# A change to a kernel

A Trainium2 kernel in raw Bass. Each change is traced through the code before it is run; then its result is given, and at the end why.

## The inputs

From the reference program:

~~~python
kernel_name = 'mk_vit_tower_d2_tok_img256_r4_8f6474'
~~~

The reference program's inputs, by name, type and shape:

~~~text
x: float32 [128, 1, 64, 1000]
L0_tok_weight: float32 [1600, 64]
L0_tok_bias: float32 [64]
L0_attn_Wq: float32 [64, 64]
L0_attn_Wk: float32 [64, 64]
L0_attn_Wv: float32 [64, 64]
L0_attn_Wo: float32 [64, 64]
L0_ffn_router_w1: float32 [64, 32]
L0_ffn_router_b1: float32 [32]
L0_ffn_router_w2: float32 [32, 6]
L0_ffn_router_b2: float32 [6]
L0_ffn_expert_w1: float32 [6, 64, 64]
L0_ffn_expert_b1: float32 [6, 64]
L0_ffn_expert_w2: float32 [6, 64, 64]
L0_ffn_expert_b2: float32 [6, 64]
L0_ffn_expert_w3: float32 [6, 64, 64]
L0_ffn_expert_b3: float32 [6, 64]
L1_attn_Wq_comp: float32 [64, 64]
L1_attn_Wkv_comp: float32 [64, 64]
L1_attn_Wqc: float32 [64, 48]
L1_attn_Wqr: float32 [64, 16]
L1_attn_Wkc: float32 [64, 48]
L1_attn_Wkr: float32 [64, 16]
L1_attn_Wv: float32 [64, 64]
L1_ffn_router_w: float32 [8, 64]
L1_ffn_w1: float32 [8, 64, 64]
L1_ffn_b1: float32 [8, 64]
L1_ffn_w2: float32 [8, 64, 64]
L1_ffn_b2: float32 [8, 64]
~~~

## The kernel

This version passes the check below. Parts that the changes do not touch are left out, as marked.

~~~python
from contextlib import ExitStack
import concourse.bass as bass
import numpy as np
from concourse import mybir
F32 = mybir.dt.float32
F32R = mybir.dt.float32r
BF16 = mybir.dt.bfloat16
ALU = mybir.AluOpType
ACT = mybir.ActivationFunctionType
AX_X = mybir.AxisListType.X
B = 128
R = 64
T = 1000
PW, SW = 25, 12
L = (T - PW) // SW + 1
D = 64
G = 8
NG = B // G
NPAIR = G // 2
HALF = NPAIR * L
E0, E1 = 6, 8
EP = 8
RH = 32
# ... lines 24 to 31 stand in the diff
MULTIPLY_IN, SCALE_IN = (2, 3), (4, 5)
RING = 3
AHEAD = 3
def constants():
    l = np.arange(L)
    count = np.maximum(l, 1).astype(np.float32)
    relu_mask = (l[:, None] <= l[None, :]).astype(np.float32) / count[None, :]
    causal_bias = np.where(l[None, :] <= l[:, None], 0.0, -BIG).astype(np.float32)
    half = (D - ROPE0) // 2
    theta = (np.float32(1.0) / np.power(np.float32(10000.0), np.arange(half, dtype=np.float32) / np.float32(half))).astype(np.float32)
    angle = (np.arange(L, dtype=np.float32)[:, None] * theta[None, :]).astype(np.float32)
    cos, sin = np.cos(angle).astype(np.float32), np.sin(angle).astype(np.float32)
    rope = np.zeros((2, 2, 2, D - ROPE0, L), np.float32)
    place = np.zeros((2, 2, 2, D - ROPE0, 2, D), np.float32)
# ... lines 46 to 50 left out
    out = {
        "c_ident": np.eye(128, dtype=np.float32),
        "c_relu_mask": relu_mask,
        "c_causal_bias": causal_bias,
        "c_rope": rope.reshape(128, L),
# ... lines 56 to 70 stand in the diff
    for g in range(first, NG):
        step(g)
def exists(g):
    return 0 <= g < NG
def wait(eng, sem, value):
    if value > 0:
        eng.wait_ge(sem, value)
def go(program, stops=-1):
    while stops and next(program, program) is not program:
        stops -= 1
class Chain:
    def __init__(self, eng, sem):
        self.eng, self.sem, self.k = eng, sem, 0
    def mark(self, ins):
        ins.then_inc(self.sem, 1)
# ... lines 86 to 89 left out
    def __call__(self, ins):
        self.mark(ins)
# ... lines 92 to 100 left out
def build(nc, A, out):
    with ExitStack() as ctx:
        def sb(name, shape, dt=F32):
            return ctx.enter_context(nc.sbuf_tensor(name, shape, dt))
        psum = ctx.enter_context(nc.psum_tensor("bank", [128, 8, 512], F32))
# ... lines 106 to 113 left out
        ident16 = sb("ident16", [128, 128], BF16)
        def sem(name):
            return ctx.enter_context(nc.semaphore(name))
        attn = [relu_weights(nc, A, sb, sem, ident), rope_weights(nc, A, sb, sem, ident)]
        moe = [moe_weights(nc, A, sb, sem, layer) for layer in (0, 1)]
# ... lines 119 to 123 left out
        with ExitStack() as inner:
            P = stage_patches(nc, A, inner, sem, banks, h, stats, ident, ident16, attn, moe, norm[0])
        Z = zeroed_tiles(sb, sem)
        R = stage_relu_attention(nc, ctx, sem, psum, h, stats, ident, attn, norm[0], norm[1], Z, P, moe[0])
        with ExitStack() as inner:
            M = stage_moe(nc, inner, sem, psum, h, stats, ident, ident16, 0, moe[0], norm[1], norm[2], Z, R, None, moe[1])
            S = stage_rope_attention(nc, inner, sem, psum, h, stats, ident, attn[1], norm[2], norm[3], Z, M)
        with ExitStack() as inner:
            N = stage_moe(nc, inner, sem, psum, h, stats, ident, ident16, 1, moe[1], norm[3], None, Z, S, out, None)
# ... lines 133 to 231 left out
                go(n, 1)
                go(s)
                go(n)
def zeroed_tiles(sb, sem):
# ... lines 236 to 244 stand in the diff
    def sb(name, shape, dt=F32):
        return stack.enter_context(nc.sbuf_tensor(name, shape, dt))
    def sem(name):
        return new_sem(name)
    x = A["x"].rearrange("(k s) o r t -> (s o r) k t", s=2)
    image = [sb(f"image{p}", [128, NPAIR, T]) for p in range(3)]
    cols = [sb(f"cols{p}", [128, SW, UNIT // 2, NBLOCK]) for p in (0, 1)]
    weight = sb("tok_weight", [128, PW, D])
    bias = sb("tok_bias", [128, 1])
    fm = [[sb(f"tok_fm{p}{s}", [128, HALF]) for s in (0, 1)] for p in (0, 1)]
# ... lines 255 to 264 left out
    w = A["L0_tok_weight"].rearrange("(r c) d -> r c d", c=PW)
    b1 = A["L0_tok_bias"].rearrange("(d a) -> d a", a=1)
    def sync(sp):
        def load(g):
            for q in (0, 1):
                sp.dma_start(image[g % 3][:, 2 * q:2 * q + 2, :], x[:, NPAIR * g + 2 * q:NPAIR * g + 2 * q + 2, :]).then_inc(loaded[g % 3][q], 16)
# ... lines 271 to 277 left out
        for W in moe:
            W.load(sp)
    def gpsimd(pool):
        for W in (*attn, *moe):
# ... lines 282 to 284 left out
    def scalar(act):
        for s in (0, 1):
            act.dma_start(weight[s * R:(s + 1) * R, :, :], w).then_inc(weights, 16)
        for s in (0, 1):
            act.dma_start(bias[s * D:(s + 1) * D, :], b1).then_inc(consts, 16)
        act.dma_start(ident[:], A["c_ident"]).then_inc(consts, 16)
        act.wait_ge(consts, 3 * 16)
        for u in range(NU):
# ... lines 293 to 295 left out
            for s in (0, 1):
                act.activation(fm[u % 2][s][:], sum_bank[u % 2][s][:, 0:HALF], ACT.Gelu, bias=bias[:]).then_inc(activated, 1)
# ... lines 298 to 347 left out
    def vector(dve):
        scale = following.scale(dve, 0)
        def part(g, q):
# ... lines 351 to 357 left out
        def store(u):
            dve.wait_ge(turned, u + 1)
            for s in (0, 1):
                ins = dve.tensor_copy(h[:, UNIT * u + s:UNIT * u + UNIT:2, :], turn_bank[s][0:L, :].rearrange("p (b d) -> p b d", d=D))
            ins.then_inc(stored, 1)
        def statistics(g):
            dve.wait_ge(stored, g // 2 + 1)
            for b in range(G):
                ins = dve.bn_stats(slot(stats, g, b), slot(h, g, b))
            ins.then_inc(following.counted, 1)
# ... lines 368 to 370 left out
        dve.tensor_copy(ident16[:], ident[:]).then_inc(own, 1)
# ... lines 372 to 394 left out
class LayerNorm:
# ... lines 396 to 405 left out
    def mark(self, ins):
        self.k += 1
        ins.then_inc(self.own, 1)
    def link(self, dve, ins):
        self.mark(ins)
        dve.wait_ge(self.own, self.k)
    def scale(self, dve, part):
        first, end = ((0,) + self.ends)[part:part + 2]
        cols = slice(G * first, G * end)
# ... lines 415 to 438 left out
        dve.scalar_tensor_tensor(self.rstd[:, cols], q, 1.5 * 0.375, d, ALU.add, ALU.mult).then_inc(self.scaled, 1)
    def count(self, dve, g):
        for b in range(G):
            ins = dve.bn_stats(slot(self.stats, g, b), slot(self.h, g, b))
        ins.then_inc(self.counted, 1)
    def rows(self, g):
        return self.xn[g % 3][:].rearrange("p (b d) -> p b d", d=D)
    def normalise(self, pool, g):
# ... lines 447 to 449 left out
        pool.tensor_tensor(self.centred[:], slots(self.h, g), mean.broadcast_to([L, G, D]), ALU.subtract).then_inc(self.shifted, 1)
        pool.wait_ge(self.shifted, g + 1)
        if self.halves:
            pool.tensor_tensor(self.rows(g).rearrange("p (j s) d -> p s j d", s=2), self.centred[:].rearrange("p (s j) d -> p s j d", s=2),
                               self.rstd[:, G * g:G * g + G].rearrange("p (s j) -> p s j", s=2).unsqueeze(3).broadcast_to([L, 2, NPAIR, D]),
                               ALU.mult).then_inc(self.normed, 1)
        else:
            pool.tensor_tensor(self.rows(g), self.centred[:], rstd.broadcast_to([L, G, D]), ALU.mult).then_inc(self.normed, 1)
def relu_weights(nc, A, sb, sem, ident):
    W = Tiles()
    raw = sb("ra_raw", [D, 4, D])
    wo_t = sb("ra_wo_t", [D, D])
    W.qk = sb("ra_w_qk", [128, 128])
    W.vo = sb("ra_w_vo", [128, 128])
    W.mask = sb("ra_mask", [L, L])
# ... lines 465 to 468 left out
    def load(eng):
        for i, n in enumerate(("L0_attn_Wq", "L0_attn_Wk", "L0_attn_Wv", "L0_attn_Wo")):
            eng.dma_start(raw[:, i, :], A[n]).then_inc(loaded, 16)
        eng.dma_start(W.mask[:], A["c_relu_mask"]).then_inc(loaded, 16)
# ... lines 473 to 491 left out
    W.clear, W.load, W.multiply, W.put = clear, load, multiply, place
    W.placed, W.n_placed = placed, 5
    return W
def rope_weights(nc, A, sb, sem, ident):
    W = Tiles()
# ... lines 497 to 499 left out
    W.w = sb("sa_w", [128, 4, 128])
    W.place = sb("sa_place", [128, 128])
    W.rope = sb("sa_rope", [128, L])
    W.bias = sb("sa_bias", [L, L])
# ... lines 504 to 506 left out
    def load(eng):
        for i, n in enumerate(("L1_attn_Wq_comp", "L1_attn_Wkv_comp")):
            eng.dma_start(comp[:, i, :], A[n]).then_inc(loaded, 16)
        for i, n in enumerate(("L1_attn_Wqc", "L1_attn_Wkc")):
            eng.dma_start(heads[:, i, 0:ROPE0], A[n]).then_inc(loaded, 16)
        for i, n in enumerate(("L1_attn_Wqr", "L1_attn_Wkr")):
            eng.dma_start(heads[:, i, ROPE0:D], A[n]).then_inc(loaded, 16)
        eng.dma_start(heads[:, 2, :], A["L1_attn_Wv"]).then_inc(loaded, 16)
        eng.dma_start(W.rope[:], A["c_rope"]).then_inc(loaded, 16)
        eng.dma_start(W.place[:], A["c_place"]).then_inc(loaded, 16)
        eng.dma_start(W.bias[:], A["c_causal_bias"]).then_inc(loaded, 16)
# ... lines 518 to 529 left out
    def place(dve, k, bank):
# ... lines 531 to 535 left out
        for s in (0, 1):
            rows, cols = slice(s * D, (s + 1) * D), slice(s * D, (s + 1) * D)
            for i in (0, 1):
                dve.tensor_copy(W.w[rows, i, s * D:s * D + ROPE0], bank[rows, D * i:D * i + ROPE0]).then_inc(placed, 1)
                for a in (0, 1):
                    at = D * i + (2 * a + s) * (D - ROPE0)
                    dve.tensor_copy(W.w[rows, 2, at:at + D - ROPE0], bank[rows, D * i + ROPE0:D * i + D]).then_inc(placed, 1)
            dve.tensor_copy(W.w[rows, 3, cols], bank[rows, 2 * D:3 * D]).then_inc(placed, 1)
    W.clear, W.load, W.multiply, W.put = clear, load, multiply, place
    W.placed, W.n_placed = placed, 15
    return W
def stage_relu_attention(nc, stack, new_sem, psum, h, stats, ident, weights, mine, following, Z, before, later):
    def sb(name, shape, dt=F32):
        return stack.enter_context(nc.sbuf_tensor(name, shape, dt))
    def sem(name):
        return new_sem("ra_" + name)
    xt = [sb(f"ra_xt{p}", [128, HALF]) for p in (0, 1)]
    q = [sb(f"ra_q{p}", [128, HALF]) for p in (0, 1)]
    W = weights[0]
    x_bank, q_bank, v_bank, o_bank = psum[:, 0, :], psum[:, 1, :], psum[:, 6, :], [psum[:, 7, :], psum[:, 5, :]]
    s_bank = psum[0:L, 2:4, :].rearrange("p s (j c) -> p (s j) c", c=128)[:, :, 0:L]
    normed = mine.normed
    v, pt = Z.v, Z.pt
# ... lines 559 to 565 left out
    weighed = sem("weighed")
    mixed = sem("mixed")
    added = sem("added")
    def gpsimd(pool):
        pool.wait_ge(before.parted, 4 * NU)
# ... lines 571 to 577 stand in the diff
            mine.normalise(pool, f)
        for f in range(AHEAD, NG):
            step(f)
            if f == NG - 2:
# ... lines 582 to 587 left out
    def scalar(act):
        def copy_x(g):
            act.wait_ge(x_turned, g + 1)
            act.activation(xt[g % 2][:], x_bank[:, 0:HALF], ACT.Copy).then_inc(x_ready, 1)
        def copy_qv(g):
            act.wait_ge(q_done, g + 1)
            wait(act, scored, g - 1)
            act.activation(q[g % 2][:], q_bank[:, 0:HALF], ACT.Copy).then_inc(q_ready, 1)
            act.wait_ge(v_done, g + 1)
            wait(act, mixed, g - 2)
            if g == 0:
                act.wait_ge(Z.pool_cleared, 4)
# ... lines 600 to 612 left out
    def tensor(pe):
        def turn(g):
# ... lines 615 to 618 left out
            for j in range(NPAIR):
                mm = pe.transpose(x_bank[:, L * j:L * j + L], mine.rows(g)[:, 2 * j:2 * j + 2, :], ident[0:L, 0:L])
            mm.then_inc(x_turned, 1)
        def project(g):
# ... lines 623 to 627 left out
            pe.matmul(q_bank[:, 0:HALF], W.qk[:], xt[g % 2][:], start=True, stop=True).then_inc(q_done, 1)
            wait(pe, v_ready, g)
            for j in range(NPAIR):
                mm = pe.matmul(v_bank[0:L, 128 * j:128 * j + 128], xt[g % 2][:, L * j:L * j + L], W.vo[:], start=True, stop=True)
            mm.then_inc(v_done, 1)
        def image(b):
            at = 128 * (b % NPAIR) + D * (b // NPAIR)
            return slice(at, at + D)
# ... lines 636 to 650 left out
        def score(g):
# ... lines 652 to 655 left out
            for j in range(NPAIR):
                at = slice(L * j, L * j + L)
                for s in (0, 1):
                    rows = slice(s * D, (s + 1) * D)
# ... lines 660 to 673 left out
    def vector(dve):
        scale_mine, scale_next, scale_more = mine.scale(dve, 2), following.scale(dve, 0), following.scale(dve, 1)
        prepare = later.prepare(dve)
        for i, t in enumerate(pt):
            dve.memset(t[:], 0.0).then_inc(Z.dve_cleared, 1)
        dve.wait_ge(Z.dve_cleared, 2)
        yield
        def add(g):
            dve.wait_ge(mixed, g + 1)
            dve.tensor_tensor(slots(h, g), o_bank[g % 2][0:L, :].rearrange("p (b d) -> p b d", d=D), slots(h, g), ALU.add).then_inc(added, 1)
        def statistics(g):
            dve.wait_ge(added, g + 1)
            for b in range(G):
                ins = dve.bn_stats(slot(stats, g, b), slot(h, g, b))
            ins.then_inc(following.counted, 1)
        def weigh(g):
            dve.wait_ge(scored, g + 1)
            wait(dve, mixed, g - 1)
            dve.scalar_tensor_tensor(
                pt[g % 2][0:L], s_bank, 0.0, W.mask[:].unsqueeze(1).broadcast_to([L, G, L]), ALU.max, ALU.mult).then_inc(weighed, 1)
# ... lines 694 to 717 left out
def stage_rope_attention(nc, stack, new_sem, psum, h, stats, ident, W, mine, following, Z, before):
    def sb(name, shape, dt=F32):
        return stack.enter_context(nc.sbuf_tensor(name, shape, dt))
    def sem(name):
        return new_sem("sa_" + name)
    w, rope, bias = W.w, W.rope, W.bias
    xt = [sb(f"sa_xt{p}", [128, HALF]) for p in (0, 1)]
# ... lines 725 to 741 left out
    r_done = sem("r_done")
# ... lines 743 to 768 left out
    def scalar(act):
        def copy_x(g):
            act.wait_ge(x_turned, g + 1)
            act.activation(xt[g % 2][:], xo_bank[:, 0:HALF], ACT.Copy).then_inc(x_ready, 1)
# ... lines 773 to 812 left out
    def tensor(pe):
# ... lines 814 to 820 left out
        def project(g):
# ... lines 822 to 827 left out
            pe.matmul(rv_bank[:, 0:HALF], w[:, 2, :], x, start=True, stop=True).then_inc(r_done, 1)
        def place(g):
            pe.wait_ge(r_turned, g + 1)
            for i in (0, 1):
                rows = slice(i * D, (i + 1) * D)
# ... lines 833 to 839 left out
        def score(g):
            pe.wait_ge(qk_ready, g + 1)
            wait(pe, biased, g)
            for j in range(NPAIR):
                at = slice(L * j, L * j + L)
                for s in (0, 1):
                    rows = slice(s * D, (s + 1) * D)
# ... lines 847 to 856 left out
        def image(b):
            at = 128 * (b % NPAIR) + D * (b // NPAIR)
# ... lines 859 to 904 left out
    def vector(dve):
        def rope_parts(g):
            dve.wait_ge(r_done, g + 1)
            wait(dve, qk_done, g)
            dve.tensor_tensor(turned[:], rv_bank[:, 0:HALF].rearrange("p (j l) -> p j l", l=L),
                              rope[:].unsqueeze(1).broadcast_to([128, NPAIR, L]), ALU.mult).then_inc(r_turned, 1)
        def mask(g):
            dve.wait_ge(scored, g + 1)
            wait(dve, raised, G * g - G)
            dve.tensor_tensor(masked[g % 2][:], s_bank, bias[:].unsqueeze(1).broadcast_to([L, G, L]), ALU.add).then_inc(biased, 1)
# ... lines 915 to 917 left out
            dve.tensor_scalar(low[g % 2][:], top[:], -SCALE, None, ALU.mult).then_inc(shifted, 1)
        def add(g):
# ... lines 920 to 923 left out
            dve.tensor_tensor(mixed_sb[:], xo_bank[0:L, :].rearrange("p (b d) -> p b d", d=D),
                              share[:].unsqueeze(2).broadcast_to([L, G, D]), ALU.mult).then_inc(scaled, 1)
# ... lines 926 to 931 left out
        def statistics(g):
            dve.wait_ge(added, g + 1)
            for b in range(G):
                ins = dve.bn_stats(slot(stats, g, b), slot(h, g, b))
            ins.then_inc(following.counted, 1)
# ... lines 937 to 968 left out
def moe_weights(nc, A, sb, sem, layer):
    last = layer == 1
    E = E1 if last else E0
    NP = E // 2
    tag = f"m{layer}_"
    W = Tiles()
    W.w1 = sb(tag + "w1", [128, E, D])
    W.b1 = sb(tag + "b1", [128, NP])
    S = 1 if last else 2
# ... lines 978 to 998 stand in the diff
            pool.memset(t[:], 0.0).then_inc(W.cleared, 1)
            pool.wait_ge(W.cleared, i + 1)
    def load(eng):
        def get(dst, src):
            W.n_loads += 1
            eng.dma_start(dst, src).then_inc(W.loaded, 16)
        w_in, b_in = A["L1_ffn_w1" if last else "L0_ffn_expert_w1"], A["L1_ffn_b1" if last else "L0_ffn_expert_b1"]
        w_out, b_out = A["L1_ffn_w2" if last else "L0_ffn_expert_w3"], A["L1_ffn_b2" if last else "L0_ffn_expert_b3"]
        eng.wait_ge(W.cleared, len(zeroed))
        with nc.allow_non_contiguous_dma(reason="small biases"):
            for s in (0, 1):
                get(W.w1[s * D:(s + 1) * D, :, :], w_in.rearrange("e d h -> d e h"))
# ... lines 1011 to 1019 stand in the diff
            for s in (0, 1):
                if last:
                    get(W.wr[s * D:(s + 1) * D, s * EP:s * EP + E], A["L1_ffn_router_w"].rearrange("e d -> d e"))
                else:
                    get(W.wr[s * D:(s + 1) * D, s * RH:(s + 1) * RH], A["L0_ffn_router_w1"])
# ... lines 1025 to 1033 stand in the diff
            nonlocal done
            done += 1
            ins.then_inc(W.prepared, 1)
            dve.wait_ge(W.prepared, done)
        dve.wait_ge(W.loaded, W.n_loads * 16)
        link(dve.tensor_copy(W.sel[:], W.sel_raw[:]))
        yield
        for j in range(3):
            src = W.bo_raw if j == 0 else W.bo_rest
# ... lines 1043 to 1054 stand in the diff
def stage_moe(nc, stack, new_sem, psum, h, stats, ident, ident16, layer, W, mine, following, Z, before, out, later):
    last = layer == 1
    E = E1 if last else E0
    NP = E // 2
    LAST = NP - 1
    FRONT = 4
# ... lines 1061 to 1066 left out
    else:
# ... lines 1068 to 1074 left out
        COUNT = {(0, LAST): NG - 1}
    def pair_of(g, r):
        return g // 2 + 2 if last and r < 2 and g % 2 else (g + 2) // 2 if g % 2 == 0 else (g + 1) // 2
    def sb(name, shape, dt=F32):
        return stack.enter_context(nc.sbuf_tensor(f"m{layer}_{name}", shape, dt))
    def sem(name):
        return new_sem(f"m{layer}_{name}")
    xt = [sb(f"xt{p}", [128, HALF]) for p in range(FRONT + 2)]
    h1 = [sb(f"h1_{n}", [128, 2, HALF]) for n in range(RING)]
    h2 = None if last else [sb(f"h2_{n}", [128, 2, HALF]) for n in range(RING)]
    hm = [sb(f"hm{k}", [128, 2, HALF]) for k in range(NP)]
    osb = sb("osb", [128, HALF])
    unused = sb("unused", [L, 1])
    lg = [sb(f"lg{p}", [L, 2 * G, E]) for p in (0, 1)]
    top = sb("top", [L, 2, G])
    ev, idx = sb("ev", [L, 2 * G, E]), sb("idx", [L, 2 * G, E])
    s1, s2 = sb("s1", [L, 2 * G, E]), sb("s2", [L, 2 * G, E])
    cw, rest = sb("cw", [L, 2 * G, E]), sb("rest", [L, 2 * G, E])
    small = sb("small", [L, 8, 2 * G])
    fin = [sb(f"fin{p}", [L, G, D]) for p in (0, 1)] if last else None
    if last:
        back, front, h1_bank, cb_bank = psum[:, 0, :], psum[:, 1, :], psum[:, 2:4, 0:HALF], psum[:, 6:8, 0:HALF]
        o_banks = [psum[:, 4, 0:HALF], psum[:, 5, 0:HALF]]
    else:
        h1_bank, cb_bank, h2_bank = psum[:, 0:2, 0:HALF], psum[:, 2:4, 0:HALF], psum[:, 6:8, 0:HALF]
        front = back = psum[:, 4, :]
        o_bank = psum[:, 5, :]
    normed = mine.normed
    prepared = W.prepared
# ... lines 1104 to 1109 stand in the diff
    r_ready = sem("r_ready")
    routed = sem("routed")
    lg_read = sem("lg_read")
    exp_a, exp_in, exp_b = sem("exp_a"), sem("exp_in"), sem("exp_b")
# ... lines 1114 to 1138 left out
    def gpsimd(pool):
# ... lines 1140 to 1145 left out
        if following is not None:
# ... lines 1147 to 1149 left out
    def scalar(act):
        def copy_x(f):
# ... lines 1152 to 1155 left out
                wait(act, h1_done, (f - FRONT - 1) * NP)
            act.activation(xt[f % len(xt)][:], turn_bank(f)[:, 0:HALF], ACT.Copy).then_inc(x_ready, 1)
        def router_hidden(f):
            if f == 0:
# ... lines 1160 to 1166 stand in the diff
        def weight_of_second(n):
            act.wait_ge(exp_in, n + 1)
            if last:
                act.activation(small[:, 3, :], small[:, 2, :], ACT.Tanh, scale=-0.5).then_inc(exp_b, 1)
            else:
                act.activation(small[:, 4, :], small[:, 3, :], ACT.Exp).then_inc(exp_b, 1)
        def round_part(n, i):
            if i == 0:
                act.wait_ge(cw_ready, n + 1)
# ... lines 1176 to 1187 stand in the diff
            act.wait_ge(h1_done, n + 1)
            wait(act, hm_ready if last else h2_done, n + 1 - RING)
            act.activation(h1[n % RING][:], h1_bank, ACT.Gelu if last else ACT.Relu, bias=W.b1[:, k:k + 1]).then_inc(h1_ready, 1)
        def hidden2(g, k):
# ... lines 1192 to 1194 left out
            for s in (0, 1):
                ins = act.activation(h2[n % RING][:, s, :], h2_bank[:, s, :], ACT.Relu, bias=W.b2[:, s, k:k + 1])
            ins.then_inc(h2_ready, 1)
        def output(g):
            act.wait_ge(o_done, g + 1)
            wait(act, o_turned, g)
            act.activation(osb[:], o_bank[:, 0:HALF], ACT.Copy).then_inc(o_ready, 1)
# ... lines 1202 to 1221 left out
        for g in range(NG):
            f = g + FRONT
            for k in range(NP):
                if k < LAST:
                    hidden1(g, k + 1)
                elif exists(g + 1):
# ... lines 1228 to 1256 left out
    def tensor(pe):
        def turn(f):
            pe.wait_ge(normed, f + 1)
            if last and f <= FRONT:
                if f == 0:
                    pe.wait_ge(before.scaled, NG - 4)
                elif f == FRONT:
                    pe.wait_ge(before.p_ready, NG)
                elif f < 3:
# ... lines 1266 to 1268 left out
            elif last or f < FRONT:
                wait(pe, lg_read, f)
            else:
                pe.wait_ge(c_ready, f - FRONT + 1)
            for j in range(NPAIR):
                mm = pe.transpose(turn_bank(f)[:, L * j:L * j + L], mine.rows(f)[:, 2 * j:2 * j + 2, :], ident[0:L, 0:L])
# ... lines 1275 to 1291 stand in the diff
            if g >= 2:
                pe.wait_ge(added, g - 1)
            elif last:
# ... lines 1295 to 1303 stand in the diff
            wait(pe, h1_ready, n)
            for s in (0, 1):
                rows = slice(s * D, (s + 1) * D)
                for e in (0, 1):
                    mm = pe.matmul(h1_bank[e * D:(e + 1) * D, s, :], W.w1[rows, 2 * k + e, :], xt[g % len(xt)][rows, :], start=True, stop=True)
            mm.then_inc(h1_done, 1)
        def spread(g, k):
            n = g * NP + k
            if n == 0:
                pe.wait_ge(prepared, W.n_prepared)
            pe.wait_ge(c_ready, g + 1)
            wait(pe, hm_ready, n)
# ... lines 1316 to 1322 stand in the diff
            n = g * NP + k
            pe.wait_ge(h1_ready, n + 1)
            wait(pe, h2_ready, n)
            for s in (0, 1):
                for e in (0, 1):
                    rows, at = slice(e * D, (e + 1) * D), (e + s) % 2
                    mm = pe.matmul(h2_bank[at * D:(at + 1) * D, s, :], W.w2[rows, k, :], h1[n % RING][rows, s, :], start=True, stop=True)
            mm.then_inc(h2_done, 1)
        def sum_pair(g, k):
# ... lines 1332 to 1334 left out
                if g == 0 and not last:
                    pe.wait_ge(before.added, NG)
            for s in (0, 1):
                cols = slice(s * D, (s + 1) * D)
                if last:
                    for e in (0, 1):
                        rows = slice(e * D, (e + 1) * D)
                        mm = pe.matmul(o_banks[e][cols, :], W.wo[rows, 0, k, :], hm[k][rows, s, :], start=(k == 0), stop=False)
                else:
                    mm = pe.matmul(o_bank[cols, 0:HALF], W.wo[:, s, k, :], hm[k][:, s, :], start=(k == 0), stop=False)
# ... lines 1345 to 1357 stand in the diff
            if not last and exists(g + 1 + FRONT):
                pe.wait_ge(lg_read, g + 2 + FRONT)
            else:
                pe.wait_ge(c_ready, min(g + 2, NG))
            if g == NG - 1:
                pe.wait_ge(added, g)
            for j in range(NPAIR):
                mm = pe.transpose(back[0:L, 128 * j:128 * j + 128], osb[:, L * j:L * j + L], ident[:])
# ... lines 1366 to 1396 left out
        def pair_before(g, k, step):
            if k:
                step(g, k - 1)
            elif exists(g - 1):
                step(g - 1, LAST)
        def step0(g):
            f = g + FRONT
            for k in range(NP):
                if k < LAST:
                    layer1(g, k + 1)
                elif exists(g + 1):
# ... lines 1408 to 1412 left out
                if (g, k) == (NG - 1, LAST):
# ... lines 1414 to 1429 left out
        def step1(g):
            f = g + FRONT
            for k in range(NP):
                if k < LAST:
                    layer1(g, k + 1)
                elif exists(g + 1):
# ... lines 1436 to 1458 left out
        if not last:
            spread(NG - 1, LAST)
            yield
        sum_pair(NG - 1, LAST)
# ... lines 1463 to 1465 left out
    def vector(dve):
        ch = Chain(dve, chain)
        def wide(t, n=2 * G):
            return t.unsqueeze(2).broadcast_to([L, n, E])
        firsts = W.first[:].unsqueeze(1).broadcast_to([L, 2 * G, E])
        def take_logits(f):
            dve.wait_ge(routed, f + 1)
            bank = front[0:L, 0:G * EP].rearrange("p (b e) -> p b e", e=EP)[:, :, 0:E]
            here = lg[f // 2 % 2][:, G * (f % 2):G * (f % 2) + G, :]
            if last:
                dve.tensor_copy(here, bank).then_inc(lg_read, 1)
                return
# ... lines 1478 to 1489 stand in the diff
                    ch(ins)
# ... lines 1491 to 1497 stand in the diff
                else:
                    ch.mark(ins)
        def route_last(n, r):
            src = lg[n % 2]
            second = small[:, 2, :]
            ch.settle()
            if r == 0:
                dve.wait_ge(lg_read, 2 * n + 2)
                ch(dve.tensor_reduce(small[:, 0, :], src[:], AX_X, ALU.max))
                ch.mark(dve.tensor_tensor(src[:], src[:], wide(small[:, 0, :]), ALU.subtract))
            if r == 1:
                ch.mark(dve.scalar_tensor_tensor(idx[:], src[:], 0.0, firsts, ALU.is_ge, ALU.mult))
            if r == 2:
# ... lines 1511 to 1513 left out
                ch(dve.scalar_tensor_tensor(rest[:], s1[:], -BIG, src[:], ALU.mult, ALU.add))
                dve.tensor_reduce(second, rest[:], AX_X, ALU.max).then_inc(exp_in, 1)
                dve.wait_ge(exp_in, n + 1)
            if r == 3:
                ch(dve.tensor_tensor(idx[:], rest[:], wide(second), ALU.subtract))
                ch(dve.scalar_tensor_tensor(rest[:], idx[:], 0.0, firsts, ALU.is_ge, ALU.mult))
                ch.mark(dve.tensor_reduce(small[:, 1, :], rest[:], AX_X, ALU.max))
            if r == 4:
                ch.mark(dve.tensor_tensor(s2[:], rest[:], wide(small[:, 1, :]), ALU.is_equal))
            if r == 5:
                dve.wait_ge(exp_b, n + 1)
                ch.mark(dve.tensor_scalar(small[:, 6, :], small[:, 3, :], 0.5, 0.5, ALU.mult, ALU.add))
                ch(dve.tensor_scalar(small[:, 7, :], small[:, 3, :], -0.5, 0.5, ALU.mult, ALU.add))
                ch.mark(dve.tensor_tensor(s1[:], s1[:], wide(small[:, 6, :]), ALU.mult))
                ch(dve.tensor_tensor(s2[:], s2[:], wide(small[:, 7, :]), ALU.mult))
                dve.tensor_tensor(cw[:], s1[:], s2[:], ALU.add).then_inc(cw_ready, 1)
# ... lines 1530 to 1532 left out
        def route(n, k):
            second = small[:, 2, :]
            ch.settle()
            if k == 0:
# ... lines 1537 to 1539 left out
                ch(dve.scalar_tensor_tensor(idx[:], ev[:], 1.0, firsts, ALU.is_ge, ALU.mult))
                ch(dve.tensor_reduce(small[:, 1, :], idx[:], AX_X, ALU.max))
                ch.mark(dve.tensor_tensor(s1[:], idx[:], wide(small[:, 1, :]), ALU.is_equal))
            if k == 1:
                ch.mark(dve.reciprocal(small[:, 6, :], small[:, 5, :]))
                ch(dve.scalar_tensor_tensor(rest[:], s1[:], -4.0, ev[:], ALU.mult, ALU.add))
                ch(dve.tensor_reduce(second, rest[:], AX_X, ALU.max))
                dve.scalar_tensor_tensor(small[:, 3, :], second, -1.0, small[:, 6, :], ALU.add, ALU.mult).then_inc(exp_in, 1)
                ch.mark(dve.tensor_tensor(idx[:], rest[:], wide(second), ALU.subtract))
            if k == 2:
                ch(dve.scalar_tensor_tensor(rest[:], idx[:], 0.0, firsts, ALU.is_ge, ALU.mult))
                ch(dve.tensor_reduce(small[:, 1, :], rest[:], AX_X, ALU.max))
                ch.mark(dve.tensor_tensor(s2[:], rest[:], wide(small[:, 1, :]), ALU.is_equal))
            if k == 3:
# ... lines 1554 to 1556 left out
                ch.mark(dve.tensor_tensor(small[:, 7, :], small[:, 4, :], small[:, 6, :], ALU.mult))
            if k == 4:
                ch.mark(dve.tensor_tensor(s1[:], s1[:], wide(small[:, 6, :]), ALU.mult))
# ... lines 1560 to 1563 left out
        def weigh(g, k):
# ... lines 1565 to 1569 left out
            dve.tensor_tensor(hm[k][:], cb_bank, src[n % RING][:], ALU.mult).then_inc(hm_ready, 1)
        def output(g):
            dve.wait_ge(o_done, g + 1)
            wait(dve, o_turned, g)
            dve.tensor_tensor(osb[:], o_banks[0], xt[g % len(xt)][:], ALU.add).then_inc(o_even, 1)
            dve.wait_ge(o_even, g + 1)
            dve.tensor_tensor(osb[:], o_banks[1], osb[:], ALU.add).then_inc(o_ready, 1)
        def residual(g):
# ... lines 1578 to 1581 left out
            dve.tensor_tensor(dst, back[0:L, :].rearrange("p (b d) -> p b d", d=D), slots(h, g), ALU.add).then_inc(added, 1)
        def statistics(g):
            dve.wait_ge(added, g + 1)
            for b in range(G):
                ins = dve.bn_stats(slot(stats, g, b), slot(h, g, b))
            ins.then_inc(following.counted, 1)
# ... lines 1588 to 1667 left out
def kernel(**inputs):
# ... lines 1669 to 1671 left out
    arrays, A = {}, {}
    for name in _INS:
        a = np.ascontiguousarray(inputs[name])
        arrays[f"in_{name}_dram"] = a
        A[name] = nc.dram_tensor(f"in_{name}_dram", a.shape, mybir.dt.from_np(a.dtype), kind="ExternalInput").ap()
    for name, a in constants().items():
        arrays[f"{name}_dram"] = np.ascontiguousarray(a)
        A[name] = nc.dram_tensor(f"{name}_dram", a.shape, mybir.dt.from_np(a.dtype), kind="ExternalInput").ap()
# ... lines 1680 to 1683 left out
~~~

## The check

Each version is built for the chip and then run in the instruction-level simulator with its race detector on. The run must end, and the outputs must be finite and agree with the reference within bounds. A version can fail by a data race, a semaphore race, a deadlock, NaN or inf, wrong values, a read of memory that it has not written, or a refusal by the build. The simulator fills memory that was never written with NaN and refuses most reads of bytes that still belong to an earlier tile. The race detector takes semaphore waits and drains, with what follows from them, as order. Queue order serves between TensorE's matmuls and transposes, except in the row-tile case below; on another engine it does not order a compute instruction's write after an earlier compute instruction's read, whatever the distance. It also counts as data races, when nothing orders them, two engines on one PSUM bank and 32-partition quadrant, reads included; two matmuls from different row tiles of one tiling mode into one bank and quadrant; and two Pool instructions in which different Q7 cores both read or both write the same 16 partitions, the cores being counted from each operand's start partition. A wait on an engine's compute instruction covers its earlier compute instructions. Most reads of SBUF or PSUM bytes last written under another tensor's name are refused, padding included.

## Change 1, to the kernel above

~~~diff
--- before.py
+++ after.py
@@ -24,8 +24,7 @@
 ROPE0 = 48
 EPS = 1e-5
 BIG = 1e30
-CP = 32
-NR = 3 * CP
+COPIES = {E0: 3, E1: 2}
 UNIT = 16
 NU = B // UNIT
 NBLOCK = L + (PW - 1) // SW
@@ -56,15 +55,17 @@
         "c_place": place.reshape(128, 128),
     }
     for tag, E in (("0", E0), ("1", E1)):
-        sel = np.zeros((2, 2, CP, E // 2, 2, D), np.float32)
-        part = np.zeros((3, CP, 3), np.float32)
+        copies = COPIES[E]
+        sel = np.zeros((2, D, E // 2, 2, D), np.float32)
+        part = np.zeros((2, D, 3), np.float32)
         for i in range(3):
-            part[i, :, i] = 1.0
+            if i < copies:
+                part[:, 3 * E * i:3 * E * (i + 1), i] = 1.0
             for e in range(E):
-                sel[0, 0, EP * i + e, e // 2, e % 2, :] = 1.0
-                sel[1, 0, EP * i + e, e // 2, (e + (E == E0)) % 2, :] = 1.0
-        out["c_sel" + tag] = sel.reshape(4 * CP, E // 2 * 2 * D)
-        out["c_part" + tag] = part.reshape(NR, 3)
+                sel[0, E * i + e, e // 2, e % 2, :] = 1.0
+                sel[1, E * i + e, e // 2, (e + (E == E0)) % 2, :] = 1.0
+        out["c_sel" + tag] = sel.reshape(2 * D, E // 2 * 2 * D)
+        out["c_part" + tag] = part.reshape(2 * D, 3)
         out["c_first" + tag] = np.tile((E - np.arange(E)).astype(np.float32), (L, 1))
     return out
 def in_groups(step, first=0):
@@ -236,9 +237,10 @@
     Z = Tiles()
     Z.v = [sb(f"v{p}", [128, NPAIR * 2 * D]) for p in range(4)]
     Z.pt = [sb(f"pt{p}", [128, G, L]) for p in (0, 1)]
-    Z.cp = sb("cp", [L, 2 * G, 3, CP], BF16)
-    Z.ct = [sb(f"ct{p}", [128, G, L], BF16) for p in (0, 1)]
-    Z.rh = sb("rh", [2 * RH + 1, HALF])
+    Z.cp = sb("cp", [L, 2 * G, D], BF16)
+    Z.ct = [sb(f"ct{p}", [128, NPAIR, L], BF16) for p in (0, 1)]
+    Z.rh = sb("rh", [4 * RH, HALF // 2])
+    Z.ones = sb("ones", [1, L])
     Z.pool_cleared, Z.dve_cleared = sem("z_pool_cleared"), sem("z_dve_cleared")
     return Z
 def stage_patches(nc, A, stack, new_sem, banks, h, stats, ident, ident16, attn, moe, following):
@@ -571,7 +573,7 @@
         for t in (*v, *Z.ct, Z.cp, Z.rh):
             pool.memset(t[:], 0.0).then_inc(Z.pool_cleared, 1)
         pool.wait_ge(Z.pool_cleared, 8)
-        pool.memset(Z.rh[2 * RH:2 * RH + 1, :], 1.0).then_inc(Z.pool_cleared, 1)
+        pool.memset(Z.ones[:], 1.0).then_inc(Z.pool_cleared, 1)
         pool.wait_ge(Z.pool_cleared, 9)
         def step(f):
             wait(pool, x_turned, f - 2)
@@ -978,21 +980,23 @@
     RC = 2 * EP if last else 2 * RH
     W.wr = sb(tag + "wr", [128, RC])
     W.wo = sb(tag + "wo", [128, S, NP, D])
-    W.bo_raw, W.bo_rest = sb(tag + "bo_raw", [NR, D]), sb(tag + "bo_rest", [NR, D])
-    W.bo_part = sb(tag + "bo_part", [NR, D], BF16)
-    W.bo_sum = sb(tag + "bo_sum", [NR, D])
+    W.bo_raw, W.bo_rest = sb(tag + "bo_raw", [128, D]), sb(tag + "bo_rest", [128, D])
+    W.bo_part = sb(tag + "bo_part", [128, D], BF16)
+    W.bo_sum = sb(tag + "bo_sum", [128, D])
     W.bo = sb(tag + "bo", [128, D], BF16)
-    W.part = sb(tag + "part", [NR, 3])
+    W.bo_third = sb(tag + "bo_third", [128, D], BF16) if last else None
+    W.part = sb(tag + "part", [128, 3])
     W.sel_raw = sb(tag + "sel_raw", [128, NP * 128])
     W.sel = sb(tag + "sel", [128, NP * 128], BF16)
     W.first = sb(tag + "first", [L, E])
     if not last:
         W.w2 = sb(tag + "w2", [128, NP, D])
         W.b2 = sb(tag + "b2", [128, 2, NP])
-        W.br1 = sb(tag + "br1", [2 * RH, 1])
-        W.wr2 = sb(tag + "wr2", [2 * RH + 1, 2 * EP])
+        W.br1 = sb(tag + "br1", [4 * RH, 1])
+        W.wr2 = sb(tag + "wr2", [4 * RH, 4 * EP])
+        W.br2 = sb(tag + "br2", [1, G * EP])
     W.loaded, W.cleared, W.prepared = sem(tag + "loaded"), sem(tag + "cleared"), sem(tag + "prepared")
-    zeroed = (W.wr, W.bo_raw, W.bo) + (() if last else (W.wr2,))
+    zeroed = (W.wr, W.bo_raw) + (() if last else (W.wr2, W.br2))
     W.n_loads = 0
     def clear(pool):
         for i, t in enumerate(zeroed):
@@ -1011,9 +1015,9 @@
                 get(W.b1[s * D:(s + 1) * D, :], b_in.rearrange("(k e) h -> e h k", e=2)[s])
                 for i in range(S):
                     get(W.wo[s * D:(s + 1) * D, i, :, :], w_out.rearrange("(k e) h d -> e h k d", e=2)[(s + i) % 2])
-            for r in range(3):
-                for i in range(3):
-                    get(W.bo_raw[r * CP + i * EP:r * CP + i * EP + E, :], b_out)
+            for s in (0, 1):
+                for r in range(3 * COPIES[E]):
+                    get(W.bo_raw[s * D + r * E:s * D + r * E + E, :], b_out)
             get(W.part[:], A[f"c_part{layer}"])
             get(W.sel_raw[:], A[f"c_sel{layer}"])
             get(W.first[:], A[f"c_first{layer}"])
@@ -1025,9 +1029,12 @@
                     for i in (0, 1):
                         get(W.b2[s * D:(s + 1) * D, i, :], A["L0_ffn_expert_b2"].rearrange("(k e) h -> e h k", e=2)[(s + i) % 2])
                     get(W.w2[s * D:(s + 1) * D, :, :], A["L0_ffn_expert_w2"].rearrange("(k e) h f -> e h k f", e=2)[s])
-                    get(W.br1[s * RH:(s + 1) * RH, :], A["L0_ffn_router_b1"].rearrange("(r a) -> r a", a=1))
-                    get(W.wr2[s * RH:(s + 1) * RH, s * EP:s * EP + E], A["L0_ffn_router_w2"])
-                    get(W.wr2[2 * RH:2 * RH + 1, s * EP:s * EP + E], A["L0_ffn_router_b2"].rearrange("(a e) -> a e", a=1))
+                    for i in (s, 2 + s):
+                        get(W.br1[i * RH:(i + 1) * RH, :], A["L0_ffn_router_b1"].rearrange("(r a) -> r a", a=1))
+                        get(W.wr2[i * RH:(i + 1) * RH, i * EP:i * EP + E], A["L0_ffn_router_w2"])
+            if not last:
+                for b in range(G):
+                    get(W.br2[:, b * EP:b * EP + E], A["L0_ffn_router_b2"].rearrange("(a e) -> a e", a=1))
     def prepare(dve):
         done = 0
         def link(ins):
@@ -1043,12 +1050,14 @@
             link(dve.tensor_copy(W.bo_part[:], src[:]))
             if j == 0:
                 link(dve.tensor_scalar(W.bo_sum[:], W.bo_part[:], W.part[:, j:j + 1], None, ALU.mult))
+            elif j == COPIES[E]:
+                link(dve.tensor_scalar(W.bo_third[:], W.bo_part[:], W.part[:, 0:1], None, ALU.mult))
             else:
                 link(dve.scalar_tensor_tensor(W.bo_sum[:], W.bo_part[:], W.part[:, j:j + 1], W.bo_sum[:], ALU.mult, ALU.add))
             if j < 2:
                 link(dve.tensor_tensor(W.bo_rest[:], src[:], W.bo_part[:], ALU.subtract))
                 yield
-        link(dve.tensor_copy(W.bo[0:NR, :], W.bo_sum[:]))
+        link(dve.tensor_copy(W.bo[:], W.bo_sum[:]))
     W.clear, W.load, W.prepare = clear, load, prepare
     W.n_prepared = 10
     return W
@@ -1104,6 +1113,7 @@
     def turn_bank(f):
         return psum[:, (0, 2, 3, 2, 4)[f], :] if last and f <= FRONT else front
     cp, ct, rh = Z.cp, Z.ct, Z.rh
+    cp_parts = cp[:, :, 0:3 * E * COPIES[E]].rearrange("p b (r i e) -> p b r i e", r=COPIES[E], i=3)
     x_turned = sem("x_turned")
     x_ready = sem("x_ready")
     r_done = sem("r_done")
@@ -1160,7 +1170,7 @@
                 act.wait_ge(Z.pool_cleared, 9)
             act.wait_ge(r_done, f + 1)
             wait(act, routed, f)
-            act.activation(rh[0:2 * RH, :], front[0:2 * RH, 0:HALF], ACT.Relu, bias=W.br1[:]).then_inc(r_ready, 1)
+            act.activation(rh[:], front[:, 0:HALF // 2], ACT.Relu, bias=W.br1[:]).then_inc(r_ready, 1)
         def exponents(n):
             act.wait_ge(lg_read, 2 * n + 2)
             act.activation(ev[:], lg[n % 2][:], ACT.Exp).then_inc(exp_a, 1)
@@ -1176,12 +1186,12 @@
                 act.wait_ge(c_turned, 2 * n)
             else:
                 act.wait_ge(rest_ready, 2 * n + i)
-            act.activation(cp[:, :, :, i * EP:i * EP + E], (cw if i == 0 else rest)[:].unsqueeze(2).broadcast_to([L, 2 * G, 3, E]),
+            act.activation(cp_parts[:, :, :, i, :], (cw if i == 0 else rest)[:].unsqueeze(2).broadcast_to([L, 2 * G, COPIES[E], E]),
                            ACT.Copy).then_inc(cp_ready if i == 2 else rounded, 1)
         def combine(g):
             act.wait_ge(c_turned, g + 1)
             wait(act, o_done, g - 1)
-            act.activation(ct[g % 2][0:NR, :, :], back[0:NR, 0:G * L // 2].bitcast(BF16).rearrange("p (b l) -> p b l", l=L),
+            act.activation(ct[g % 2][:], back[:, 0:HALF // 2].bitcast(BF16).rearrange("p (b l) -> p b l", l=L),
                            ACT.Copy).then_inc(c_ready, 1)
         def hidden1(g, k):
             n = g * NP + k
@@ -1275,17 +1285,21 @@
             mm.then_inc(x_turned, 1)
         def router(f):
             pe.wait_ge(x_ready, f + 1)
-            pe.matmul(front[0:2 * RH, 0:HALF], W.wr[:], xt[f % len(xt)][:], start=True, stop=True).then_inc(r_done, 1)
+            for c in (0, 1):
+                mm = pe.matmul(front[2 * RH * c:2 * RH * (c + 1), 0:HALF // 2], W.wr[:], xt[f % len(xt)][:, c * HALF // 2:(c + 1) * HALF // 2], start=True, stop=True)
+            mm.then_inc(r_done, 1)
         def logits(f):
             pe.wait_ge(x_ready if last else r_ready, f + 1)
             if last and f <= FRONT:
                 wait(pe, lg_read, f)
-            for j in range(NPAIR):
-                o = front[0:L, 2 * EP * j:2 * EP * j + 2 * EP]
-                if last:
-                    mm = pe.matmul(o, xt[f % len(xt)][:, L * j:L * j + L], W.wr[:], start=True, stop=True)
-                else:
-                    mm = pe.matmul(o, rh[:, L * j:L * j + L], W.wr2[:], start=True, stop=True)
+            if last:
+                for j in range(NPAIR):
+                    mm = pe.matmul(front[0:L, 2 * EP * j:2 * EP * j + 2 * EP], xt[f % len(xt)][:, L * j:L * j + L], W.wr[:], start=True, stop=True)
+            else:
+                pe.matmul(front[0:L, 0:G * EP], Z.ones[:], W.br2[:], start=True, stop=False)
+                pairs = front[0:L, 0:G * EP].rearrange("p (c j x) -> p c j x", c=2, j=2)
+                for j in (0, 1):
+                    mm = pe.matmul(pairs[:, :, j, :], rh[:, L * j:L * j + L], W.wr2[:].rearrange("p (c x) -> p c x", c=2), start=False, stop=(j == 1))
             mm.then_inc(routed, 1)
         def turn_combine(g):
             pe.wait_ge(cp_ready, g // 2 + 1)
@@ -1295,9 +1309,9 @@
                 wait(pe, c_ready, g)
             else:
                 pe.wait_ge(lg_read, FRONT + g)
-            for b in range(G):
-                mm = pe.transpose(back[0:NR, b * L // 2:(b + 1) * L // 2].bitcast(BF16),
-                                  cp[:, G * (g % 2) + b].rearrange("p i c -> p (i c)"), ident16[0:L, 0:L])
+            for j in range(NPAIR):
+                b = G * (g % 2) + 2 * j
+                mm = pe.transpose(back[:, j * L // 2:(j + 1) * L // 2].bitcast(BF16), cp[:, b:b + 2, :].rearrange("p b c -> p (b c)"), ident16[0:L, 0:L])
             mm.then_inc(c_turned, 1)
         def layer1(g, k):
             n = g * NP + k
@@ -1316,7 +1330,7 @@
             for s in (0, 1):
                 rows = slice(s * D, (s + 1) * D)
                 for e in (0, 1):
-                    mm = pe.matmul(cb_bank[e * D:(e + 1) * D, s, :], W.sel[rows, 128 * k + D * e:128 * k + D * e + D], ct[g % 2][rows, s:G:2, :],
+                    mm = pe.matmul(cb_bank[e * D:(e + 1) * D, s, :], W.sel[rows, 128 * k + D * e:128 * k + D * e + D], ct[g % 2][rows, :, :],
                                    start=True, stop=True)
             mm.then_inc(cb_done, 1)
         def layer2(g, k):
@@ -1345,13 +1359,12 @@
             mm.then_inc(o_pairs, 1)
         def finish_sum(g):
             for s in (0, 1):
-                cols = slice(s * D, (s + 1) * D)
+                half = slice(s * D, (s + 1) * D)
                 if last:
-                    for e in (0, 1):
-                        rows = slice(e * D, (e + 1) * D)
-                        mm = pe.matmul(o_banks[e][cols, :], W.bo[rows, :], ct[g % 2][rows, s:G:2, :], start=False, stop=True)
+                    for e, bias in enumerate((W.bo, W.bo_third)):
+                        mm = pe.matmul(o_banks[e][half, :], bias[half, :], ct[g % 2][half, :, :], start=False, stop=True)
                 else:
-                    mm = pe.matmul(o_bank[cols, 0:HALF], W.bo[0:NR, :], ct[g % 2][0:NR, s:G:2, :], start=False, stop=True)
+                    mm = pe.matmul(o_bank[half, 0:HALF], W.bo[half, :], ct[g % 2][half, :, :], start=False, stop=True)
             mm.then_inc(o_done, 1)
         def turn_output(g):
             pe.wait_ge(o_ready, g + 1)
@@ -1478,12 +1491,11 @@
             ch(dve.tensor_reduce(top[:, f % 2, :], bank, AX_X, ALU.max))
             dve.tensor_tensor(here, bank, wide(top[:, f % 2, :], G), ALU.subtract).then_inc(lg_read, 1)
         def split(n, i):
-            at = slice(i * EP, i * EP + E)
             if not last or n == 0:
                 if i == 0 and n == 0:
                     dve.wait_ge(Z.pool_cleared, 7)
                 wait(dve, c_turned, 2 * n)
-                ins = dve.tensor_copy(cp[:, :, :, at], (cw if i == 0 else rest)[:].unsqueeze(2).broadcast_to([L, 2 * G, 3, E]))
+                ins = dve.tensor_copy(cp_parts[:, :, :, i, :], (cw if i == 0 else rest)[:].unsqueeze(2).broadcast_to([L, 2 * G, COPIES[E], E]))
                 if i == 2:
                     ins.then_inc(cp_ready, 1)
                 else:
@@ -1491,7 +1503,7 @@
             elif i < 2:
                 dve.wait_ge(rounded, 2 * n - 1 + i)
             if i < 2:
-                ins = dve.tensor_tensor(rest[:], (rest if i else cw)[:], cp[:, :, 0, at], ALU.subtract)
+                ins = dve.tensor_tensor(rest[:], (rest if i else cw)[:], cp_parts[:, :, 0, i, :], ALU.subtract)
                 if last:
                     ins.then_inc(rest_ready, 1)
                     dve.wait_ge(rest_ready, 2 * n + 1 + i)
~~~

### Trace

1. Inventory, in diff order.
 - Constants: CP and NR go; `COPIES = {E0: 3, E1: 2}`. L = (1000-25)//12+1 = 82, HALF = 328.
 - `c_sel`, `c_part`: two halves of 64 rows each.
 - `Z`: cp [82,16,64], ct [128,4,82], rh [128,164], new ones [1,82].
 - Pool clear: the ninth memset now writes `Z.ones`.
 - Weights: bo tiles on 128 partitions, new bo_third, wr2 [128,32], br1 [128,1], new br2 [1,64]; W.bo leaves `zeroed`.
 - Loads: bo_raw per half, br1/wr2 in four blocks, br2 in eight.
 - prepare: a bo_third branch.
 - stage_moe: cp_parts; ACT rh, round_part and combine; PE router, logits, turn_combine, spread, finish_sum; DVE split.

2. Does the column layout of cp agree with the constants? `cp_parts` is "(r i e)", so column = 3E*r + E*i + e. Width is 54 for E=6 with 3 copies and 48 for E=8 with 2, both within 64. `sel[0, E * i + e, ...]` picks copy 0 and all three weight parts. `part[:, 3 * E * i:3 * E * (i + 1), i]` gives copy i the bias part i. bo_raw is loaded with `range(3 * COPIES[E])` blocks of E rows, 9*6 = 54 and 6*8 = 48. These agree.

3. Columns 48 to 53 of cp keep layer 0 values in layer 1. Do they leak? They meet rows 48 to 53 of sel (zeros), of bo and of bo_third. bo_raw is zeroed there and part is zero there, so the products are zero with finite operands. Columns 54 to 63 were cleared by `pool.memset(t[:], 0.0)`.

4. Is W.bo wholly written without its clear? `dve.tensor_copy(W.bo[:], W.bo_sum[:])` covers 128 rows; bo_sum comes from bo_part, which comes from bo_raw, zeroed over all 128 rows. bo_third is written at j == 2 for E1; for E0, j never reaches 3, so the None tile is untouched. Link count: sel 1, copies 3, scalings 3, subtracts 2, final 1, total 10, which is `W.n_prepared = 10`. The PE meets it in spread at n == 0.

5. Does anything order the reads of the new names? br2 is in `zeroed`, and the loads start after `eng.wait_ge(W.cleared, len(zeroed))`. Z.ones is the ninth increment; ACT's `act.wait_ge(Z.pool_cleared, 9)` at f == 0 precedes r_ready, and layer 0's logits wait for r_ready. rh is now written on all 128 partitions by `act.activation(rh[:], ...)`, after `wait(act, routed, f)`.

6. Router in layer 0: c = 0 writes front[0:64, 0:164] from xt columns 0 to 163, c = 1 writes front[64:128] from 164 to 327. Partition is 64c + 32s + r, and br1 and wr2 blocks i in (s, 2+s) give i = 2c + s. Both matmuls have K = 128 with outputs at partitions 0 and 64, so they are legal column tiles.

7. Logits: the K = 1 matmul writes 64 columns with start=True. Then j = 0 and 1 write `pairs[:, :, j, :]`, [82,2,16], at column 32c + 16j + 8s + e, which is block b = 2(2c+j)+s. The rhs is wr2 as [128,2,16]. The bits set by the first matmul make both add. Only j = 1 carries stop=True; the Trainium skill's PSUM page says last_mm has no observable effect, so values hold. K = 1 and K = 128 are different tiling modes.

8. Combine transposes: cp[:, b:b+2, :] is [82,128], output 128 rows by 82 bf16 at 41 words times j. The skill requires aligned pairs for a 2-byte transpose: 82 is even and 164j bytes is a multiple of 4. Four of them fill 164 words, which is what ACT reads as `back[:, 0:HALF // 2].bitcast(BF16)`. Row s*64 + c holds block 2j + s, so `ct[rows, :, :]` has 328 columns in the order of xt.

9. Spread keeps bank s with row half s: `cb_bank[e * D:(e + 1) * D, s, :]` against `ct[g % 2][rows, :, :]`, rows following s. One row tile per bank, as in the older line.

10. finish_sum, layer 0: K was 96 and is now 64, while sum_pair's `W.wo[:, s, k, :]` has K = 128. s = 0 lands in quadrants 0-1 and s = 1 in quadrants 2-3 of bank 5. The two s differ in row tile but not in quadrant, and sum_pair is of another tiling mode. No same-mode clash follows.

11. finish_sum, layer 1. sum_pair: `rows = slice(e * D, (e + 1) * D)` with `o_banks[e][cols, :]`. So bank 4 is fed only by rows 0-63 and bank 5 only by rows 64-127, for both s. The removed lines kept that, with `W.bo[rows, :]` and rows by e. The new line is `mm = pe.matmul(o_banks[e][half, :], bias[half, :], ct[g % 2][half, :, :], ...)`, whose row tile follows s.
 - s=0, e=0: rows 0-63, bank 4, quadrants 0-1. Same tile as sum_pair.
 - s=0, e=1: rows 0-63, bank 5, quadrants 0-1, where sum_pair wrote from rows 64-127.
 - s=1, e=0: rows 64-127, bank 4, quadrants 2-3, where sum_pair wrote from rows 0-63.
 - s=1, e=1: same tile.
 Both use K = 64 and M = 64, hence one 64x64 tiling mode.

12. Does a wait separate them? finish_sum is printed whole and holds none. sum_pair ends with `mm.then_inc(o_pairs, 1)`, but no printed PE line waits on o_pairs. At the tail, `sum_pair(NG - 1, LAST)` is followed by three unseen lines. In the middle the calls are unseen too, where a later layer1 wait might happen to cover it. The old scheme needed no such wait, since every bank kept one row tile. The skill's PSUM page says that different row tiles may not access one bank at the same time and that software must synchronise them. Queue order gives no help across row tiles of one tiling mode in one bank and quadrant under the check.

13. Remaining places. SBUF falls: cp loses 1024 bytes, ct 1312, rh 656, against small additions. DVE split writes three free dims, as before, with every operand starting at partition 0. The round_part and split waits are unchanged. No cycle is likely, because the diff adds or removes no wait line, and the thresholds on `W.cleared` and `W.loaded` follow `len(zeroed)` and `W.n_loads`.

14. Weighing: arithmetic, layouts, clears and waits close. The one break is in layer 1's finish_sum, where two of four matmuls accumulate into a bank and quadrant last written from the other row tile, with no printed ordering. The values would probably still be right in order, so the expected failure is a reported PSUM race between TensorE writes. The doubt is an unseen wait between sum_pair and finish_sum.

Verdict before the run: it fails with a data race (chance of passing: 21 in 100).

### Result

The version failed with a data race.

~~~text
PsumBankConflict: PSUM bank conflict (core 0): PE WRITE(bank) and the earlier PE WRITE(bank) both use PSUM bank 5, partitions 0-31, and nothing orders them: the earlier instruction is PE instruction #3051 and engine PE is only synchronized with PE instructions through #3041. PSUM collision: two Tensor Engine matmuls from different row tiles (stationary operands at SBUF partitions 64 and 0, tiling mode 64x64) write the same PSUM bank quadrant (partitions 0-63 and 0-63) without ordering. The PE array runs different row tiles of one tiling mode concurrently; on trn2 this is NRT error 1004 (PSUM_COLLISION) at 4 or more fp32 columns per matmul and silently wrong sums at 1-2 columns.
Prior Instruction I-6012 :  PE Matmult out=[dt.float32@bank_set+2560:[[4096, 64], [1, 328]]] in=[dt.float32@m1_hm3_set+41984:[[656, 64], [1, 328]], dt.float32@m1_wo_set+16576:[[256, 64], [1, 64]]] start_tensor_calc=False stop_tensor_calc=False tile_size=(64, 64) tile_position=(64, 0) 
Current Instruction I-6016 :  PE Matmult out=[dt.float32@bank_set+2560:[[4096, 64], [1, 328]]] in=[dt.bfloat16@ct0_set:[[328, 64], [1, 328]], dt.bfloat16@m1_bo_third_set:[[64, 64], [1, 64]]] start_tensor_calc=False stop_tensor_calc=True tile_size=(64, 64) tile_position=(0, 0) 
~~~

## Trying a fix

Step 11 found this fault; its case s=0, e=1 is the message. PE #3051, `m1_hm3` from partition 64, and `m1_bo_third` from partition 0 are 64x64 tiles on bank 5, partitions 0-63. The repair must keep bank s for row half s, since both banks are summed.

~~~diff
--- before.py
+++ after.py
@@ -1354,5 +1354,5 @@
                     for e in (0, 1):
                         rows = slice(e * D, (e + 1) * D)
-                        mm = pe.matmul(o_banks[e][cols, :], W.wo[rows, 0, k, :], hm[k][rows, s, :], start=(k == 0), stop=False)
+                        mm = pe.matmul(o_banks[e][cols, :], W.wo[rows, 0, k, :], hm[k][rows, s, :], start=(k == 0), stop=(k == LAST and e != s))
                 else:
                     mm = pe.matmul(o_bank[cols, 0:HALF], W.wo[:, s, k, :], hm[k][:, s, :], start=(k == 0), stop=False)
@@ -1363,5 +1363,5 @@
                 if last:
                     for e, bias in enumerate((W.bo, W.bo_third)):
-                        mm = pe.matmul(o_banks[e][half, :], bias[half, :], ct[g % 2][half, :, :], start=False, stop=True)
+                        mm = pe.matmul(o_banks[s][half, :], bias[half, :], ct[g % 2][half, :, :], start=False, stop=(e == 1))
                 else:
                     mm = pe.matmul(o_bank[half, 0:HALF], W.bo[half, :], ct[g % 2][half, :, :], start=False, stop=True)
~~~

Both bias matmuls of half s now go to `o_banks[s][half, :]`, which `sum_pair` feeds from the same row tile, so each bank keeps one row tile. The vector engine's `output` adds both banks, so the sum is unchanged except for rounding. The two regions that lose a bias matmul get their stop flag at `LAST`. Matmul and semaphore counts stay. The remaining risk is a value fault in layer 1 that the early failure hid. Chance of passing: 90 in 100.

The patched version passed the check.

The run confirms that the two hunks together, with `o_banks[s]` for both bias matmuls, are enough for the check; the patched version was not run on a chip. It cures the fault: in layer 1 `sum_pair` and `finish_sum` feed bank 4 only from rows 0-63 and bank 5 only from rows 64-127, with no wait added and nothing of the change given up. The "must" in the paragraph before the patch is too strict: a wait for `sum_pair`'s matmuls before `finish_sum` would also order the writes. The `stop=(k == LAST and e != s)` hunk was not left out in any run, so its need is not proven.

## Why change 1 failed

The deciding rule stands in the message and on the Trainium skill's PSUM page: different row tiles of one tiling mode may not write one bank and quadrant unordered. Before the change, `W.bo[rows, :]`, with rows by `e`, gave `finish_sum` the row tile that `sum_pair` uses for the same bank, so queue order was enough. A chip can be harmed: where such writes overlap at 328 columns, the page gives error 1004.

The trace in hindsight. The forecast was right. Steps 11 and 12 decided it. One sentence of step 10 is false: it says that the two s "differ in row tile but not in quadrant", yet s = 0 writes quadrants 0-1 and s = 1 writes quadrants 2-3, as the sentence before it says. They share no quadrant, so the step's conclusion for layer 0 stands. Step 12 left the unseen callers open; the message settles that, since PE was synchronized only through #3041. Step 11's mirror case, s = 1, e = 0 on bank 4, is not named by the message; the patched version removes it as well, because `sum_pair` and `finish_sum` then write bank 4 only from rows 0-63. Step 14's view that values would probably be right in order was not run on the failing version.

To carry over. When a change moves a matmul's operands to other SBUF partitions, or its output to another PSUM bank, compare its row tile and tiling mode with those of the bank's other writers, and look for a wait wherever the row tiles differ within one mode and quadrant.
